# A change to a kernel

A Trainium2 kernel in raw Bass. Each change is traced through the code before it is run; then its result is given, and at the end why.

## The inputs

From the reference program:

~~~python
kernel_name = 'mk_gnn_resnorm_d4_gnn_r32_eb3e30'
~~~

The reference program's inputs, by name, type and shape:

~~~text
x: float32 [3125, 64]
src: int32 [103125]
dst: int32 [103125]
edge_attr_16: float32 [103125, 16]
edge_attr_32: float32 [103125, 32]
edge_weight1: float32 [103125, 1]
L0_gnn_globals_: float32 [1, 64]
L0_gnn_We_kernel: float32 [16, 64]
L0_gnn_We_bias: float32 [64]
L0_gnn_epsilon: float32 [1, 1]
L0_gnn_W1: float32 [128, 256]
L0_gnn_b1: float32 [256]
L0_gnn_W2: float32 [256, 64]
L0_gnn_b2: float32 [64]
L1_gnn_u: float32 [16, 1]
L1_gnn_W1: float32 [97, 128]
L1_gnn_b1: float32 [128]
L1_gnn_W2: float32 [128, 64]
L1_gnn_b2: float32 [64]
L2_gnn_Wq: float32 [64, 128]
L2_gnn_bq: float32 [128]
L2_gnn_Wk: float32 [64, 128]
L2_gnn_bk: float32 [128]
L2_gnn_Wv: float32 [64, 128]
L2_gnn_bv: float32 [128]
L2_gnn_We: float32 [32, 128]
L2_gnn_Wp: float32 [128, 64]
L2_gnn_bp: float32 [64]
L2_gnn_ln1_g: float32 [64]
L2_gnn_ln1_b: float32 [64]
L2_gnn_ln2_g: float32 [64]
L2_gnn_ln2_b: float32 [64]
L2_gnn_W1: float32 [64, 64]
L2_gnn_b1: float32 [64]
L2_gnn_W2: float32 [64, 64]
L2_gnn_b2: float32 [64]
L3_gnn_eW1: float32 [129, 128]
L3_gnn_eb1: float32 [128]
L3_gnn_eW2: float32 [128, 128]
L3_gnn_eb2: float32 [128]
L3_gnn_nW1: float32 [192, 128]
L3_gnn_nb1: float32 [128]
L3_gnn_nW2: float32 [128, 64]
L3_gnn_nb2: float32 [64]
~~~

## The kernel

This version passes the check below. Parts that the changes do not touch are left out, as marked.

~~~python
from contextlib import ExitStack
import concourse.bass as bass
from concourse import mybir
P = 128
D = 64
NODES = 3125
BLOCKS = -(-NODES // P)
NP_ = BLOCKS * P
EDGES = 103125
TPC = 4
CH = TPC * P
TILES = 808
EP = TILES * P
CHUNKS = TILES // TPC
# ... lines 15 to 21 left out
UNITS = CHUNKS // 2
RING = 4
# ... lines 24 to 31 left out
C_EYE, C_BEFORE, C_UPPER, C_IOTA, C_ONES, C_SPARE = 0, P, 2 * P, 3 * P, 4 * P, 5 * P
C_COLS = 5 * P + BLOCKS
class Step:
# ... lines 35 to 38 left out
        self.first = isinstance(i, int) and k == 0
# ... lines 40 to 44 left out
    def landed_before(self, per_step):
        return self.uses * (16 * per_step)
def wait(eng, sem, value):
    if isinstance(value, int) and value <= 0:
        return
    eng.wait_ge(sem, value)
def pipeline(eng, parts, steps=CHUNKS, ring=RING):
    lag = max(d for _, d in parts)
    head = min(ring + lag + (steps - ring - lag) % ring, steps)
    def turn(i, k):
        for part, d in parts:
            if isinstance(i, int) and not 0 <= k - d < steps:
                continue
            part(Step(i, k - d, ring))
    for k in range(head):
        turn(0, k)
    if head < steps:
        with eng.Fori(0, (steps - head) // ring, 1) as i:
            for k in range(head, head + ring):
                turn(i, k)
    for k in range(steps, steps + lag):
        turn(0, k)
def uses_of(slot, steps, ring):
    return (steps - slot - 1) // ring + 1
def program(nc, a, out):
# ... lines 70 to 83 left out
    with top:
        def sb(name, shape, dt=F32, ctx=top):
            return ctx.enter_context(nc.sbuf_tensor(name, shape, dt))
        taken_sems = []
        def sem(name):
            taken_sems.append(nc.alloc_semaphore(name=name))
            return taken_sems[-1]
# ... lines 91 to 100 left out
        before = consts[:, C_BEFORE:C_BEFORE + P]
        upper = consts[:, C_UPPER:C_UPPER + P]
        iota = consts[:, C_IOTA:C_IOTA + P]
        ones = consts[:, C_ONES:C_ONES + P]
        spare = consts[:, C_SPARE:C_SPARE + BLOCKS]
        eye_b = sb("eye_b", [P, P], BF16)
        src_i = sb("src_i", [P, TILES], I32)
        ids_s = sb("ids_s", [P, TILES], I32)
        weight_s = sb("weight_s", [P, TILES])
# ... lines 110 to 126 left out
        def bcast_mid(ap, n):
            return ap.unsqueeze(1).to_broadcast([ap.shape[0], n, ap.shape[-1]])
        def bcast_last(ap, n):
            return ap.unsqueeze(2).to_broadcast([ap.shape[0], ap.shape[1], n])
        early_ctx = ExitStack()
        early_x = sb("early_x", [P, UNITS, D], F32, early_ctx)
        sort = ExitStack()
        keys_i = sb("keys_i", [P, 2, TILES], I32, sort)
        half_i = sb("half_i", [P, 2, 2, TILES], I32, sort)
        key = sb("key", [P, TILES], F32, sort)
        lane = [sb(f"lane{k}", [P, TILES], BF16, sort) for k in "sd"]
        blk = [sb(f"blk{k}", [P, TILES], BF16, sort) for k in "sd"]
        iota_b = sb("iota_b", [P, P], BF16, sort)
        zero_b = sb("zero_b", [P, P], BF16, sort)
        near = sb("near", [P, 2, TILES], I32, sort)
        keep_d = sb("keep_d_sb", [P, TILES], BF16, sort)
        bits = sb("bits", [P, TILES], F32, sort)
        bits_b = sb("bits_b", [P, TILES], BF16, sort)
        keep1_f = sb("keep1_f", [P, TILES + BLOCKS], F32, sort)
        zero_f = sb("zero_f", [P, 1], F32, sort)
        dst_sums = sort.enter_context(nc.psum_tensor("dst_sums", [P, 512], F32))[:, 0:BLOCKS]
        def load_keys():
            loaded, split, made = sem("k_loaded"), sem("k_split"), sem("k_made")
            with nc.Block() as block:
                @block.sync
                def _(sp):
                    sp.dma_start(consts[:, :], a["consts"]).then_inc(loaded, 16)
                    sp.dma_start(keys_i[:, 0, :], a["src_cols"]).then_inc(loaded, 16)
                    sp.dma_start(keys_i[:, 1, :], a["dst_cols"]).then_inc(loaded, 16)
                    sp.dma_start(src_i[:, :], a["src_rows"]).then_inc(loaded, 16)
                    for k in range(2):
                        sp.dma_start(near[:, k, :], a["dst_after"][1 - k:EP + 1 - k].rearrange("(p f) -> p f", p=P)).then_inc(loaded, 16)
                    sp.dma_start(x[:, :, :], a["x"].rearrange("(b p) f -> p b f", p=P)).then_inc(loaded, 16)
                @block.vector
                def _(dve):
                    dve.memset(eps_col[:, :], LN_EPS)
                    dve.wait_ge(loaded, 112)
                    for k in range(2):
                        dve.tensor_scalar(half_i[:, k, 0, :], keys_i[:, k, :], P - 1, None,
                                          ALU.bitwise_and).then_inc(split, 1)
                        dve.tensor_scalar(half_i[:, k, 1, :], keys_i[:, k, :], 7, None,
                                          ALU.logical_shift_right).then_inc(split, 1)
                    dve.tensor_copy(eye_b[:, :], eye)
                    dve.tensor_copy(iota_b[:, :], iota)
                    dve.tensor_copy(key[:, :], keys_i[:, 0, :])
                    dve.wait_ge(split, 4)
                    for k in range(2):
                        dve.tensor_copy(lane[k][:, :], half_i[:, k, 0, :])
                        last = dve.tensor_copy(blk[k][:, :], half_i[:, k, 1, :])
                    last = dve.tensor_tensor(keep_d[:, :], near[:, 0, :], near[:, 1, :], ALU.is_equal)
                    last.then_inc(made, 1)
                    dve.wait_ge(made, 1)
        def source_histogram(sums):
            with ExitStack() as ctx:
                idx = sb("h_idx", [P, RING, 1], I32, ctx)
                early = sb("h_early", [P, RING, D], F32, ctx)
                idx_made, moved = sem("h_idxs"), sem("h_moved")
                got = [sem(f"h_got{s}") for s in range(RING)]
                deep = 2 * RING
                hot_lane = sb("h_lane", [P, deep, TPC, P], BF16, ctx)
                hot_blk = sb("h_blk", [P, deep, TPC, BLOCKS], BF16, ctx)
                zeroed, lanes, blks, added, final = (sem("h_" + n) for n in ("zeroed", "lanes", "blks", "added", "final"))
                with nc.Block() as block:
                    @block.vector
                    def _(dve):
# ... lines 192 to 199 stand in the diff
                                              ALU.is_equal).then_inc(blks, 1)
                        pipeline(dve, [(hot, 0)], ring=deep)
                    @block.gpsimd
                    def _(pool):
                        def gather(un):
                            wait(pool, got[un.s], un.landed_before(1))
                            pool.tensor_copy(idx[:, un.s], src_i[:, bass.ds(un.n * TPC, 1)]).then_inc(idx_made, 1)
                            wait(pool, idx_made, un.n + 1)
                            wait(pool, moved, un.n + 1 - RING)
                            hold(pool)
                            pool.indirect_dma_start(early[:, un.s, :], None, a["x"],
                                                    bass.IndirectOffsetOnAxis(idx[:, un.s, 0:1], 0)).then_inc(got[un.s], 16)
                        pipeline(pool, [(gather, 0)], UNITS, RING)
                    @block.scalar
                    def _(act):
                        def move(un):
                            wait(act, got[un.s], un.landed(1))
                            act.copy(early_x[:, bass.ds(un.n, 1), :], early[:, un.s:un.s + 1, :]).then_inc(moved, 1)
                        pipeline(act, [(move, 0)], UNITS, RING)
                        act.wait_ge(moved, UNITS)
                    @block.tensor
                    def _(pe):
                        pe.wait_ge(zeroed, 1)
                        pe.matmul(sums, zero_b[:, :], zero_b[:, 0:BLOCKS], start=True, stop=False)
                        def add(ch):
                            wait(pe, lanes, ch.n + 1)
                            wait(pe, blks, ch.n + 1)
                            for t in range(TPC):
                                mm = pe.matmul(sums, hot_lane[:, ch.s, t], hot_blk[:, ch.s, t], start=False, stop=False)
                            mm.then_inc(added, 1)
                        pipeline(pe, [(add, 0)], ring=deep)
                        pe.matmul(sums, zero_b[:, :], zero_b[:, 0:BLOCKS], start=False, stop=True).then_inc(final, 1)
                        pe.wait_ge(final, 1)
        def starts(k, sums):
            tag = "p" + "sd"[k]
            with ExitStack() as ctx:
                tot = ctx.enter_context(nc.psum_tensor(tag + "_tot", [P, 2, 64], F32))
                w = sb(tag + "_w", [P, 6, BLOCKS], F32, ctx)
                copied, prefixed, chain = sem(tag + "_copied"), sem(tag + "_prefixed"), sem(tag + "_chain")
                with nc.Block() as block:
                    @block.vector
                    def _(dve):
# ... lines 242 to 252 left out
                        link(dve.tensor_tensor_scan(incl, t0, ones[:, 0:BLOCKS], 0.0, ALU.add, ALU.mult))
# ... lines 254 to 257 left out
                        link(dve.tensor_tensor(end_i[k][:, :], t1, has[k][:, :], ALU.mult))
                        link(dve.tensor_tensor(t1, start[k][:, :], spare, ALU.subtract))
                        link(dve.tensor_tensor(t2, t1, has[k][:, :], ALU.mult))
# ... lines 261 to 263 left out
                        for j in range(1, streams):
                            border = float(j * EP // streams)
                            link(dve.tensor_scalar(t0, t1, border, None, ALU.is_gt))
                            link(dve.scalar_tensor_tensor(spans[k][:, j - 1, :], start[k][:, :], border, t0,
                                                          ALU.is_lt, ALU.mult))
                    @block.tensor
                    def _(pe):
                        pe.wait_ge(copied, 1)
                        pe.matmul(tot[:, 0, 0:BLOCKS], upper, count[k][:, :], start=True, stop=True)
                        pe.matmul(tot[:, 1, 0:BLOCKS], ones, count[k][:, :], start=True, stop=True).then_inc(prefixed, 1)
        def sort_by_source():
            with ExitStack() as ctx:
                hot_lane = sb("r_lane", [P, RING, TPC, P], BF16, ctx)
# ... lines 277 to 290 left out
                got = [bank(f"r_got{s}", ctx, P, TPC, BLOCKS) for s in range(2)]
                hot_made, eq_made, flipped, flip_copied = sem("r_hot"), sem("r_eq"), sem("r_flip"), sem("r_flipc")
                hist_made, seen_made, got_made, pick_made = sem("r_hist"), sem("r_seen"), sem("r_got"), sem("r_pick")
                place_made, place_cast, seeded = sem("r_place"), sem("r_cast"), sem("r_seeded")
                keep1_made, id_made = sem("r_keep1"), sem("r_id")
                dhot_made, dadded, final = sem("r_dhot"), sem("r_dadded"), sem("r_final")
                inited, marked, read, narrowed, written = (sem("r_" + n) for n in ("inited", "marked", "read", "narrow", "written"))
                row_in = [sem(f"r_row{s}") for s in range(RING)]
                rec_in = [sem(f"r_rec{s}") for s in range(RING)]
                sent = [sem(f"r_sent{s}") for s in range(RING)]
                with nc.Block() as block:
                    @block.sync
                    def _(sp):
# ... lines 304 to 306 left out
                        def fetch(ch):
# ... lines 308 to 312 left out
                            wait(sp, sent[ch.s], ch.landed_before(TPC))
# ... lines 314 to 323 left out
                    def _(dve):
# ... lines 325 to 328 left out
                        def hots(ch):
# ... lines 330 to 332 left out
                            dve.tensor_tensor(hot_lane[:, ch.s], bcast_mid(iota_b[:, :], TPC),
                                              bcast_last(lane[0][:, cols], P), ALU.is_equal).then_inc(hot_made, 1)
                            dve.tensor_tensor(hot_blk[:, ch.s], bcast_mid(iota_b[:, 0:BLOCKS], TPC),
                                              bcast_last(blk[0][:, cols], BLOCKS), ALU.is_equal).then_inc(hot_made, 1)
# ... lines 337 to 342 left out
                        def dst_hots(ch):
                            cols = bass.ds(ch.n * TPC, TPC)
                            wait(dve, dadded, ch.n + 1 - RING)
                            dve.tensor_tensor(dlane[:, ch.s], bcast_mid(iota_b[:, :], TPC),
                                              bcast_last(lane[1][:, cols], P), ALU.is_equal).then_inc(dhot_made, 1)
                            dve.tensor_tensor(dblk[:, ch.s], bcast_mid(iota_b[:, 0:BLOCKS], TPC),
                                              bcast_last(blk[1][:, cols], BLOCKS), ALU.is_equal).then_inc(dhot_made, 1)
                        def follow(ch):
# ... lines 351 to 353 left out
                            dve.tensor_tensor(seen[:, ch.s], hist[ch.p],
                                              bcast_mid(seen[:, ch.last, TPC - 1], TPC), ALU.add).then_inc(seen_made, 1)
                        def places(ch):
                            wait(dve, got_made, ch.n + 1)
                            wait(dve, hot_made, (ch.n + 1) * 2)
                            dve.tensor_tensor(picked[:, ch.s], got[ch.p], hot_blk[:, ch.s], ALU.mult).then_inc(pick_made, 1)
# ... lines 360 to 363 left out
                            wait(dve, sent[ch.s], ch.landed_before(TPC))
# ... lines 365 to 370 left out
                    def _(pe):
                        pe.wait_ge(seeded, 1)
                        def products(ch):
# ... lines 374 to 379 left out
                            for t in range(TPC):
                                for j in range(t + 1):
                                    mm = pe.matmul(hist[ch.p][:, t, :], hot_lane[:, ch.s, j], hot_blk[:, ch.s, j],
                                                   start=(j == 0), stop=(j == t))
                            mm.then_inc(hist_made, 1)
                        def fetch(ch):
# ... lines 386 to 388 left out
                            for t in range(TPC):
                                now = seen[:, ch.s, t - 1] if t else seen[:, ch.last, TPC - 1]
                                mm = pe.matmul(got[ch.p][:, t, :], hot_t[:, ch.s, t * P:(t + 1) * P], now,
# ... lines 392 to 399 left out
                        pipeline(pe, [(products, 0), (fetch, 1), (count_dst, 2)])
# ... lines 401 to 403 left out
                    def _(act):
                        def copy(ch):
                            wait(act, flipped, ch.n + 1)
                            wait(act, got_made, ch.n + 1 - RING)
                            act.copy(hot_t[:, ch.s], flip[ch.p]).then_inc(flip_copied, 1)
                            wait(act, sent[ch.s], ch.landed_before(TPC))
                            act.copy(rec[:, ch.s, :, RECF].bitcast(I32),
                                     keys_i[:, 1, bass.ds(ch.n * TPC, TPC)]).then_inc(id_made, 1)
                        pipeline(act, [(copy, 0)])
                    @block.gpsimd
                    def _(pool):
                        pool.wait_ge(inited, 16)
                        for b in range(BLOCKS):
                            pool.indirect_dma_start(keep_f, bass.IndirectOffsetOnAxis(mark_i[0][:, b:b + 1], 0),
                                                    zero_f[:, :], None).then_inc(marked, 16)
                        def send(ch):
                            wait(pool, place_cast, ch.n + 1)
                            wait(pool, rec_in[ch.s], ch.landed(1))
                            wait(pool, id_made, ch.n + 1)
                            hold(pool)
                            for t in range(TPC):
                                pool.indirect_dma_start(rec_s, bass.IndirectOffsetOnAxis(place_i[:, ch.s, t:t + 1], 0),
                                                        rec[:, ch.s, t, :], None).then_inc(sent[ch.s], 16)
                        pipeline(pool, [(send, 0)])
                        for s in range(RING):
                            pool.wait_ge(sent[s], uses_of(s, CHUNKS, RING) * 16 * TPC)
        def column(name, ap, ctx):
            t = sb(name, [ap.shape[0], 1], F32, ctx)
            return t, ap.rearrange("(p o) -> p o", o=1)
        def load(pairs, tag):
            done = sem(tag + "_loaded")
# ... lines 435 to 443 stand in the diff
                                        bass.IndirectOffsetOnAxis(end_i[k][:, b:b + 1], 0)).then_inc(landed[b // GB], 16)
            for s in landed:
                pool.wait_ge(s, 16 * GB)
        def no_edges(agg, k, rows=slice(0, BLOCKS)):
            return lambda dve: dve.tensor_tensor(agg[:, rows, :], agg[:, rows, :],
                                                 bcast_last(has[k][:, rows], agg.shape[2]), ALU.mult)
        class Arrival:
            def __init__(self, tag, table, k, agg, steps):
                self.table, self.k, self.agg, self.steps = table, k, agg, steps
                self.landed = [sem(f"{tag}_landed{g}") for g in range(GROUPS)]
                self.chain, self.ready = sem(tag + "_chain"), sem(tag + "_ready")
# ... lines 455 to 471 left out
        def norm(tag, src, dst, gain=None, shift=None):
            with ExitStack() as ctx:
# ... lines 474 to 476 left out
                chain, var_made, rooted = sem(tag + "_chain"), sem(tag + "_var"), sem(tag + "_root")
                with nc.Block() as block:
                    @block.vector
                    def _(dve):
# ... lines 481 to 486 left out
                        link(dve.tensor_scalar(stat[:, 1, :], stat[:, 0, :], 1.0 / D, None, ALU.mult))
                        link(dve.tensor_tensor(cent[:, :, :], src[:, :, :], bcast_last(stat[:, 1, :], D), ALU.subtract))
                        link(dve.tensor_tensor(sq[:, :, :], cent[:, :, :], cent[:, :, :], ALU.mult))
# ... lines 490 to 492 left out
                        link(dve.tensor_tensor(dst[:, :, :], cent[:, :, :], bcast_last(stat[:, 0, :], D), ALU.mult))
                        if gain is not None:
                            link(dve.tensor_tensor(dst[:, :, :], dst[:, :, :], bcast_mid(gain, BLOCKS), ALU.mult))
                            link(dve.tensor_tensor(dst[:, :, :], dst[:, :, :], bcast_mid(shift, BLOCKS), ALU.add))
                    @block.scalar
                    def _(act):
                        act.wait_ge(var_made, 1)
                        act.activation(stat[:, 3, :], stat[:, 2, :], ACT.Sqrt, bias=eps_col[:, :],
                                       scale=1.0 / D).then_inc(rooted, 1)
        def node_product(tag, src, width, w2, cols, emit, arrival=None,
                         rows=None, k=None, sparse=None, dense=None):
            with ExitStack() as ctx:
# ... lines 505 to 508 left out
                taken, flipped, copied, made, used = (sem(f"{tag}_{n}") for n in ("taken", "flipped", "copied", "made", "used"))
                with nc.Block() as block:
                    @block.scalar
                    def _(act):
                        def take(gr):
                            if arrival is not None:
                                wait(act, arrival.ready, gr.n + 1)
                            wait(act, flipped, gr.n - 1)
                            act.copy(part[:, gr.s], src[:, bass.ds(gr.n * GB, GB), 0:width]).then_inc(taken, 1)
                        def flatten(gr):
                            wait(act, flipped, gr.n + 1)
                            wait(act, made, gr.n - 1)
                            act.copy(flat[:, gr.s], flip[:, 0:GB * P]).then_inc(copied, 1)
                        pipeline(act, [(take, 0), (flatten, 0)], GROUPS, 2)
                    @block.tensor
                    def _(pe):
                        def turn(gr):
                            wait(pe, copied, gr.n)
                            wait(pe, taken, gr.n + 1)
                            hold(pe)
                            for b in range(GB):
                                mm = pe.transpose(flip[:, b * P:(b + 1) * P], part[:, gr.s, b, :], eye)
                            mm.then_inc(flipped, 1)
                        def multiply(gr):
                            wait(pe, used, gr.n)
                            wait(pe, copied, gr.n + 1)
                            hold(pe)
                            for b in range(GB):
                                mm = pe.matmul(prod[:, b, 0:cols], flat[:, gr.s, b * P:(b + 1) * P], w2, start=True, stop=True)
                            mm.then_inc(made, 1)
                        pipeline(pe, [(turn, 0), (multiply, 1)], GROUPS, 2)
                    @block.vector
                    def _(dve):
                        if arrival is not None:
                            arrival.prepare(dve)
                        def take_out(gr):
                            wait(dve, made, gr.n + 1)
                            emit(dve, gr.n, prod[:, :, 0:cols]).then_inc(used, 1)
                        pipeline(dve, [(take_out, 0)], GROUPS, 2)
                        dve.wait_ge(used, GROUPS)
                    if arrival is not None:
                        @block.gpsimd
                        def _(pool):
                            arrival.bring(pool)
                    if rows is not None:
                        scattered, stored = sem(tag + "_scattered"), sem(tag + "_stored")
                        @block.gpsimd
                        def _(pool):
                            for b in range(BLOCKS):
                                if b % GB == 0:
                                    pool.wait_ge(used, b // GB + 1)
                                pool.indirect_dma_start(sparse, bass.IndirectOffsetOnAxis(mark_i[k][:, b:b + 1], 0),
                                                        rows[:, b, 0:P], None).then_inc(scattered, 16)
                            pool.wait_ge(scattered, 16 * BLOCKS)
                        @block.sync
                        def _(sp):
                            blocks = dense.rearrange("(b p) f -> p b f", p=P)
                            for g in range(GROUPS):
                                sp.wait_ge(used, g + 1)
                                sp.dma_start(blocks[:, g * GB:(g + 1) * GB, :], rows[:, g * GB:(g + 1) * GB, P:]).then_inc(stored, 16)
                            sp.wait_ge(stored, 16 * GROUPS)
        def node_mlp(tag, parts, w2, bias1, bias2, func, dst, add, arrival=None, beside=None):
# ... lines 571 to 573 left out
            with ExitStack() as ctx:
# ... lines 575 to 584 left out
                (taken, flipped, copied, hidden, read, acted, made, used, capped, exped,
                 squared, lifted, inverted, scaled) = (sem(f"{tag}_{n}") for n in names)
                with nc.Block() as block:
                    @block.gpsimd
                    def _(pool):
                        if arrival is not None:
                            arrival.bring(pool)
                        if beside is not None:
                            beside(pool)
                    @block.scalar
                    def _(act):
                        def take(gr):
# ... lines 597 to 599 left out
                            for i, (src, w, _) in enumerate(parts):
                                act.copy(part[i][:, gr.s], src[:, bass.ds(gr.n * GB, GB), 0:w]).then_inc(taken, 1)
                        def flatten(gr):
                            wait(act, flipped, gr.n + 1)
                            wait(act, hidden, (gr.n - 1) * halves)
                            for i, (_, w, _) in enumerate(parts):
                                act.copy(flat[i][:, gr.s], flip[i][0:w, 0:GB * P]).then_inc(copied, 1)
                        def activate(gr):
                            wait(act, made, gr.n - 1)
                            for h in range(halves):
                                wait(act, hidden, gr.n * halves + (h + 1))
                                if func == "mish":
                                    wait(act, acted, (gr.n - 1) * halves)
                                    act.activation(y[:, gr.s, h], hid_ps[h][:, 0:GB * P], ACT.Identity,
                                                   bias=bias1[h]).then_inc(read, 1)
                                else:
                                    act.activation(hid[:, gr.s, h], hid_ps[h][:, 0:GB * P], func, bias=bias1[h]).then_inc(read, 1)
# ... lines 617 to 652 left out
                    def _(dve):
                        if arrival is not None:
                            arrival.prepare(dve)
                        def mish(gr):
# ... lines 657 to 661 left out
                            for h in range(halves):
# ... lines 663 to 665 left out
                                dve.scalar_tensor_tensor(q_, u_, 2.0, u_, ALU.add, ALU.mult).then_inc(squared, 1)
# ... lines 667 to 671 left out
                                dve.tensor_tensor(q_, q_, r_, ALU.mult).then_inc(scaled, 1)
                                wait(dve, scaled, n + 1)
                                wait(dve, made, gr.n - 1)
                                dve.tensor_tensor(hid[:, gr.s, h], q_, y_, ALU.mult).then_inc(acted, 1)
# ... lines 676 to 681 left out
                        dve.tensor_tensor(dst[:, :, :], dst[:, :, :], bcast_mid(bias2, BLOCKS), ALU.add).then_inc(used, 1)
                        dve.wait_ge(used, GROUPS + 1)
        def edges01():
            with ExitStack() as ctx:
                we = sb("e0_we", [32, P], F32, ctx)
                be = sb("e0_be", [P, 1], F32, ctx)
                idx = sb("e0_idx", [P, RING, 2, TPC], I32, ctx)
# ... lines 689 to 711 left out
                    def _(dve):
                        dve.memset(zero[:, :], 0.0).then_inc(zeroed, 1)
                        dve.memset(we[:, :], 0.0).then_inc(zeroed, 1)
                        dve.wait_ge(zeroed, 2)
# ... lines 716 to 722 left out
                got, in0, in1, in_keep0 = ([sem(f"e01_{n}{s}") for s in range(RING)] for n in ("got", "in0", "in1", "ik"))
# ... lines 724 to 733 left out
                with nc.Block() as block:
                    @block.gpsimd
                    def _(pool):
                        def gather(un):
                            wait(pool, got[un.s], un.landed_before(2 * TPC - 1))
                            pool.tensor_copy(idx[:, un.s], src_halves[:, :, bass.ds(un.n * TPC, TPC)]).then_inc(idx_made, 1)
                            wait(pool, idx_made, un.n + 1)
                            wait(pool, z_made, un.n + 1 - RING)
                            hold(pool)
                            for q in range(TPC):
                                for h in range(2):
                                    if (q, h) == (0, 0):
                                        continue
                                    pool.indirect_dma_start(sent_x[:, un.s, q, h, :], None, a["x"],
                                                            bass.IndirectOffsetOnAxis(idx[:, un.s, h, q:q + 1], 0)
                                                            ).then_inc(got[un.s], 16)
                        pipeline(pool, [(gather, 0)], UNITS, RING)
# ... lines 751 to 820 left out
                    def _(act):
# ... lines 822 to 847 left out
                        def bias(un):
# ... lines 849 to 865 left out
                    def _(dve):
# ... lines 867 to 876 left out
                        def mish(un):
# ... lines 878 to 881 left out
                            dve.tensor_tensor(t[:, un.p], w[:, un.p], r[:, un.p], ALU.mult).then_inc(t_made, 1)
# ... lines 883 to 885 left out
                            dve.tensor_tensor(m[:, un.p], t[:, un.p], y[:, un.s], ALU.mult).then_inc(m_made, 1)
# ... lines 887 to 890 left out
                            dve.tensor_tensor_scan(scan[:, un.p], keep0[:, un.s], m[:, un.p],
                                                   0.0 if un.first else scan[:, 1 - un.p, CH - 1:CH],
                                                   ALU.mult, ALU.add).then_inc(scanned, 1)
                        def layer1(un):
# ... lines 895 to 901 left out
                            dve.tensor_tensor_scan(sums[:, un.p], keep1[:, un.s], flat[un.p],
                                                   0.0 if un.first else sums[:, 1 - un.p, W - 1:W],
                                                   ALU.mult, ALU.add).then_inc(summed, 1)
# ... lines 905 to 910 left out
                        dve.wait_ge(ids_made, UNITS * 2)
        def edges2():
            with ExitStack() as ctx:
                we = sb("e2_we", [DE, P], F32, ctx)
                heads = sb("e2_heads", [P, P], F32, ctx)
                idx = sb("e2_idx", [P, RING, TPC], I32, ctx)
# ... lines 917 to 934 left out
                (idx_made, q_made, k_made, v_made, filled, qk_made, al_made, fresh_made, edge_made, top_made, last_made,
                 rel_made, low_made, drop_made, pr_made, fade_made, pv_made, num_made, den_made, flipped, copied) = (
                     sem("e2_s" + n) for n in names)
                got, q_in, loaded, stored = ([sem(f"e2_{n}{s}") for s in range(RING)] for n in ("got", "qi", "ld", "st_"))
                with nc.Block() as block:
                    @block.gpsimd
                    def _(pool):
                        def gather(ch):
                            wait(pool, got[ch.s], ch.landed_before(TPC))
                            pool.tensor_copy(idx[:, ch.s], src_i[:, bass.ds(ch.n * TPC, TPC)]).then_inc(idx_made, 1)
                            wait(pool, idx_made, ch.n + 1)
                            wait(pool, v_made, ch.n + 1 - RING)
                            hold(pool)
                            for t in range(TPC):
                                pool.indirect_dma_start(kv_g[:, ch.s, t, :], None, kv_tab,
                                                        bass.IndirectOffsetOnAxis(idx[:, ch.s, t:t + 1], 0)
                                                        ).then_inc(got[ch.s], 16)
                        pipeline(pool, [(gather, 0)])
# ... lines 953 to 970 left out
                    def _(pe):
# ... lines 972 to 977 left out
                        def make_qk(ch):
# ... lines 979 to 984 left out
                            wait(pe, got[ch.s], ch.landed(TPC))
# ... lines 986 to 1009 left out
                    def _(act):
                        def front(ch):
                            wait(act, loaded[ch.s], ch.landed(2))
                            wait(act, top_made, ch.n + 1 - RING)
                            act.activation(fresh[:, ch.s], keep2[:, ch.s], ACT.Copy, bias=-BIG, scale=BIG).then_inc(fresh_made, 1)
                        def weigh(ch):
                            wait(act, rel_made, ch.n + 1)
                            wait(act, pr_made, ch.n - 1)
                            act.activation(low[:, ch.p], rel[:, ch.p], ACT.Relu).then_inc(low_made, 1)
                            wait(act, fade_made, ch.n - 1)
                            act.activation(drop[:, ch.p], rel[:, ch.p], ACT.Relu, scale=-1.0).then_inc(drop_made, 1)
                            wait(act, low_made, ch.n + 1)
                            wait(act, den_made, ch.n + 1 - RING)
                            act.activation(pr[:, ch.s], low[:, ch.p], ACT.Exp, scale=-D ** -0.5).then_inc(pr_made, 1)
                            wait(act, drop_made, ch.n + 1)
                            wait(act, num_made, ch.n + 1 - RING)
                            act.activation(fade[:, ch.s], drop[:, ch.p], ACT.Exp, scale=-D ** -0.5).then_inc(fade_made, 1)
                        def store(ch):
                            wait(act, flipped, ch.n + 1)
                            wait(act, stored[ch.p], (ch.uses2) * 16)
                            act.copy(rows[:, ch.p, :, 0:P], num_p).then_inc(copied, 1)
                            act.copy(rows[:, ch.p, :, P:130], den_p[:, :, 0:D + 1:D]).then_inc(copied, 1)
# ... lines 1032 to 1038 left out
                    def _(dve):
                        dve.memset(top_end[:, 1:2], 0.0).then_inc(last_made, 1)
                        def fill(ch):
# ... lines 1042 to 1044 left out
                            dve.tensor_tensor_scan(qf[:, ch.p], keep2[:, ch.s], q_p[0],
                                                   0.0 if ch.first else qf[:, 1 - ch.p, CH - 1:CH],
                                                   ALU.mult, ALU.add).then_inc(filled, 1)
                        def multiply(ch):
# ... lines 1049 to 1051 left out
                            dve.tensor_tensor(qk[:, ch.p], qf[:, ch.p], k_p[ch.p], ALU.mult).then_inc(qk_made, 1)
# ... lines 1053 to 1070 left out
                        def sums(ch):
# ... lines 1072 to 1074 left out
                            dve.tensor_tensor(pv[:, :], pr[:, ch.s], v_p[ch.p], ALU.mult).then_inc(pv_made, 1)
# ... lines 1076 to 1078 left out
                            dve.tensor_tensor_scan(den[:, ch.p], fade[:, ch.s], pr[:, ch.s],
                                                   0.0 if ch.first else den[:, 1 - ch.p, CH - 1:CH],
                                                   ALU.mult, ALU.add).then_inc(den_made, 1)
                            wait(dve, pv_made, ch.n + 1)
                            dve.tensor_tensor_scan(num[:, ch.p], fade[:, ch.s], pv[:, :],
                                                   0.0 if ch.first else num[:, 1 - ch.p, CH - 1:CH],
                                                   ALU.mult, ALU.add).then_inc(num_made, 1)
                        pipeline(dve, [(first_max, 1), (fill, 0), (maxima, 1), (multiply, 0), (relate, 1), (sums, 2)])
        def edges3():
            with ExitStack() as ctx:
# ... lines 1089 to 1092 left out
                idx = sb("e3_idx", [P, RING, TPC], I32, ctx)
# ... lines 1094 to 1102 left out
                def cols(ap, t):
                    return tile_cols(ap[:, t // 2 * 2 * P:(t // 2 + 1) * 2 * P], t % 2, 2)
                names = ("idx", "fold", "a", "z", "af", "zs", "h1", "z2", "h2", "scan", "flip", "copy")
                (idx_made, folded, a_made, z_made, filled, zs_made, h1_made, z2_made, h2_made, scanned, flipped, copied) = (
                    sem("e3_s" + n) for n in names)
                got, a_in = ([sem(f"e3_{n}{s}") for s in range(RING)] for n in ("got", "ai"))
                kept, stored = [sem(f"e3_kp{s}") for s in range(RING)], [sem(f"e3_st{s}") for s in range(2)]
                with nc.Block() as block:
# ... lines 1111 to 1118 stand in the diff
                            for t in range(TPC):
                                pool.indirect_dma_start(b_g[:, ch.s, t, :], None, b_tab,
                                                        bass.IndirectOffsetOnAxis(idx[:, ch.s, t:t + 1], 0)
                                                        ).then_inc(got[ch.s], 16)
                        pipeline(pool, [(gather, 0)])
                    @block.sync
                    def _(sp):
                        def fetch(ch):
                            rows_ = bass.ds(ch.n * CH, CH)
                            wait(sp, a_made, ch.n + 1 - RING)
                            hold(sp)
                            sp.dma_start(a_g[:, ch.s], a_rows[rows_, :].rearrange("(u p q) f -> p u (q f)", p=P, q=2)
                                         ).then_inc(a_in[ch.s], 16)
                            wait(sp, scanned, ch.n + 1 - RING)
                            hold(sp)
                            sp.dma_start(keep3[:, ch.s], keep["s"][rows_].partition_broadcast(P)).then_inc(kept[ch.s], 16)
                        pipeline(sp, [(fetch, 0)])
                    @block.tensor
                    def _(pe):
# ... lines 1138 to 1151 left out
                        def second(ch):
# ... lines 1153 to 1155 left out
                            pe.matmul(z2[ch.p], w2[:, :], h1[:, ch.p], start=True, stop=True).then_inc(z2_made, 1)
                        def turn_out(ch):
                            wait(pe, scanned, ch.n + 1)
                            wait(pe, copied, ch.n - 1)
                            hold(pe)
                            for t in range(TPC):
                                mm = pe.transpose(back[ch.p][:, t * P:(t + 1) * P], cols(scan[:, ch.p], t), eye)
                            mm.then_inc(flipped, 1)
# ... lines 1164 to 1169 stand in the diff
                            act.activation(h1[:, ch.p], zs[:, ch.p], ACT.Silu, bias=b1[:, :]).then_inc(h1_made, 1)
                        def second(ch):
                            wait(act, z2_made, ch.n + 1)
                            wait(act, scanned, ch.n - 1)
                            act.activation(h2[:, ch.p], z2[ch.p], ACT.Silu, bias=b2[:, :]).then_inc(h2_made, 1)
                        def store(ch):
                            wait(act, flipped, ch.n + 1)
                            wait(act, stored[ch.p], ch.uses2 * 16)
                            act.copy(rows[:, ch.p].rearrange("p t f -> p (t f)"), back[ch.p]).then_inc(copied, 1)
# ... lines 1179 to 1185 stand in the diff
                    def _(dve):
                        def fold(ch):
                            wait(dve, got[ch.s], ch.landed(TPC))
                            for t in range(TPC):
                                dve.scalar_tensor_tensor(b_g[:, ch.s, t, :], w_d[:, :], weight_s[:, bass.ds(ch.n * TPC + t, 1)],
                                                         b_g[:, ch.s, t, :], ALU.mult, ALU.add).then_inc(folded, 1)
                        def fill(ch):
                            wait(dve, a_made, ch.n + 1)
# ... lines 1194 to 1196 left out
                            dve.tensor_tensor_scan(af[:, ch.p], keep3[:, ch.s], a_p[ch.p],
                                                   0.0 if ch.first else af[:, 1 - ch.p, CH - 1:CH],
                                                   ALU.mult, ALU.add).then_inc(filled, 1)
# ... lines 1200 to 1204 left out
                        def scan_(ch):
# ... lines 1206 to 1208 left out
                            dve.tensor_tensor_scan(scan[:, ch.p], keep3[:, ch.s], h2[:, ch.p],
                                                   0.0 if ch.first else scan[:, 1 - ch.p, CH - 1:CH],
                                                   ALU.mult, ALU.add).then_inc(scanned, 1)
                        pipeline(dve, [(fold, 0), (add, 1), (fill, 0), (scan_, 2)])
        def small(tag, build):
            chain = sem(tag + "_chain")
            with nc.Block() as block:
                @block.vector
                def _(dve):
                    n = 0
                    for make in build:
                        make(dve).then_inc(chain, 1)
                        n += 1
                        dve.wait_ge(chain, n)
        def bias_column(tag, w_rows, vec, base, dst, ctx):
            halves = len(dst)
            ps = ctx.enter_context(nc.psum_tensor(tag + "_ps", [P, halves], F32))
            made, added = sem(tag + "_made"), sem(tag + "_added")
            with nc.Block() as block:
                @block.tensor
                def _(pe):
                    for h in range(halves):
                        mm = pe.matmul(ps[:, h:h + 1], w_rows[:, h * P:(h + 1) * P], vec, start=True, stop=True)
                    mm.then_inc(made, 1)
                @block.vector
                def _(dve):
                    dve.wait_ge(made, 1)
                    for h in range(halves):
                        last = dve.tensor_tensor(dst[h], ps[:, h:h + 1], base[h], ALU.add)
                        last.then_inc(added, 1)
                    dve.wait_ge(added, halves)
        def nodes01():
            with ExitStack() as ctx:
# ... lines 1242 to 1285 left out
                landed1 = [sem(f"n1_landed{g}") for g in range(GROUPS)]
# ... lines 1287 to 1307 left out
        def store_rows(tag, pairs):
            done = sem(tag + "_done")
            with nc.Block() as block:
                @block.sync
                def _(sp):
                    for t, view in pairs:
                        sp.dma_start(view.rearrange("(b p) f -> p b f", p=P), t).then_inc(done, 16)
                    sp.wait_ge(done, 16 * len(pairs))
        def tables2():
            with ExitStack() as ctx:
# ... lines 1318 to 1320 left out
                bias = sb("t2_bias", [P, 3 * P], F32, ctx)
                qkv = sb("t2_qkv", [P, BLOCKS, 3 * P], F32, ctx)
                pairs = [(g[:, :], a["L2_ln1_g"].partition_broadcast(P)), (b[:, :], a["L2_ln1_b"].partition_broadcast(P))]
# ... lines 1324 to 1442 left out
~~~

## The check

Each version is built for the chip and then run in the instruction-level simulator with its race detector on. The run must end, and the outputs must be finite and agree with the reference within bounds. A version can fail by a data race, a semaphore race, a deadlock, NaN or inf, wrong values, a read of memory that it has not written, or a refusal by the build. The simulator fills memory that was never written with NaN and refuses most reads of bytes that still belong to an earlier tile. The race detector takes semaphore waits and drains, with what follows from them, as order. Queue order serves between TensorE's matmuls and transposes, except in the row-tile case below; on another engine it does not order a compute instruction's write after an earlier compute instruction's read, whatever the distance. It also counts as data races, when nothing orders them, two engines on one PSUM bank and 32-partition quadrant, reads included; two matmuls from different row tiles of one tiling mode into one bank and quadrant; and two Pool instructions in which different Q7 cores both read or both write the same 16 partitions, the cores being counted from each operand's start partition. A wait on an engine's compute instruction covers its earlier compute instructions. Most reads of SBUF or PSUM bytes last written under another tensor's name are refused, padding included.

## Change 1, to the kernel above

~~~diff
--- before.py
+++ after.py
@@ -192,8 +192,8 @@
                         dve.memset(zero_b[:, :], 0.0).then_inc(zeroed, 1)
                         def hot(ch):
                             wait(dve, added, ch.n + 1 - deep)
-                            dve.tensor_tensor(hot_lane[:, ch.s], bcast_mid(iota_b[:, :], TPC),
-                                              bcast_last(lane[0][:, bass.ds(ch.n * TPC, TPC)], P),
+                            dve.tensor_tensor(hot_lane[:, ch.s, 0:TPC - 1], bcast_mid(iota_b[:, :], TPC - 1),
+                                              bcast_last(lane[0][:, bass.ds(ch.n * TPC, TPC - 1)], P),
                                               ALU.is_equal).then_inc(lanes, 1)
                             dve.tensor_tensor(hot_blk[:, ch.s], bcast_mid(iota_b[:, 0:BLOCKS], TPC),
                                               bcast_last(blk[0][:, bass.ds(ch.n * TPC, TPC)], BLOCKS),
@@ -435,9 +435,13 @@
             with nc.Block() as block:
                 @block.sync
                 def _(sp):
-                    for t, view in pairs:
+                    for t, view in pairs[0::2]:
                         sp.dma_start(t, view).then_inc(done, 16)
                     sp.wait_ge(done, 16 * len(pairs))
+                @block.scalar
+                def _(act):
+                    for t, view in pairs[1::2]:
+                        act.dma_start(t, view).then_inc(done, 16)
         def take_ends(pool, table, k, agg, landed):
             for b in range(BLOCKS):
                 pool.indirect_dma_start(agg[:, b, :], None, table,
@@ -1111,8 +1115,6 @@
                     @block.gpsimd
                     def _(pool):
                         def gather(ch):
-                            wait(pool, got[ch.s], ch.landed_before(TPC))
-                            pool.tensor_copy(idx[:, ch.s], ids_s[:, bass.ds(ch.n * TPC, TPC)]).then_inc(idx_made, 1)
                             wait(pool, idx_made, ch.n + 1)
                             wait(pool, z_made, ch.n + 1 - RING)
                             hold(pool)
@@ -1164,6 +1166,9 @@
                         pipeline(pe, [(turn_a, 0), (turn_b, 0), (second, 1), (turn_out, 2)])
                     @block.scalar
                     def _(act):
+                        def index(ch):
+                            wait(act, got[ch.s], ch.landed_before(TPC))
+                            act.copy(idx[:, ch.s], ids_s[:, bass.ds(ch.n * TPC, TPC)]).then_inc(idx_made, 1)
                         def first(ch):
                             wait(act, zs_made, ch.n + 1)
                             wait(act, z2_made, ch.n - 1)
@@ -1179,7 +1184,7 @@
                             wait(act, copied, ch.n + 1)
                             act.dma_start(run3[bass.ds(ch.n * CH, CH), :].rearrange("(u p q) f -> p u (q f)", p=P, q=2),
                                           rows[:, ch.p]).then_inc(stored[ch.p], 16)
-                        pipeline(act, [(first, 1), (second, 1), (store, 2)])
+                        pipeline(act, [(index, 0), (first, 3), (second, 3), (store, 4)])
                         for s in range(2):
                             act.wait_ge(stored[s], uses_of(s, CHUNKS, 2) * 16)
                     @block.vector
~~~

### Trace

1. The hunks, in diff order.
 - Hunk 1, `source_histogram`, `hot`: the write to `hot_lane[:, ch.s]` ([P, 4, P] BF16) becomes a write to `hot_lane[:, ch.s, 0:TPC - 1]` ([P, 3, P]), with `lane[0]` read over 3 columns. Semaphore `lanes`. `hot_blk` is unchanged.
 - Hunk 2, `load`: the even pairs stay on sync, the odd pairs move to a new scalar block. Semaphore `done`.
 - Hunk 3, `edges3`, pool `gather`: the wait on `got[ch.s]` and the `tensor_copy` into `idx` are removed.
 - Hunk 4, `edges3`, scalar: a new `index` does that wait and copy, incrementing `idx_made`.
 - Hunk 5, the scalar pipeline goes from distances 1, 1, 2 to 0, 3, 3, 4.

2. Hunk 1, shapes. `TPC = 4`, so the output is `hot_lane[:, ch.s, 0:3]`, [128, 3, 128]. The first input is `bcast_mid(iota_b[:, :], 3)`, [128, 3, 128]; the second is `bcast_last(lane[0][:, bass.ds(ch.n * 4, 3)], P)`, [128, 3, 128]. All agree, and all are BF16 in SBUF, legal for VectorE. The column start is `ch.n * 4`: chunk 0 reads columns 0 to 2, chunk 100 reads 400 to 402, chunk 201 reads 804 to 806. All are inside 808 columns. Nothing here gives the build a reason to refuse.

3. Hunk 1, coverage. Does anything read the fourth tile of a slot? The TensorE part is `for t in range(TPC): mm = pe.matmul(sums, hot_lane[:, ch.s, t], hot_blk[:, ch.s, t], start=False, stop=False)`. Here t runs over 0, 1, 2, 3.
 - Chunk 0: slot 0 of `deep = 8`. VectorE writes `hot_lane[:, 0, 0:3]`, TensorE reads `hot_lane[:, 0, 3]`.
 - Chunk 7: slot 7, tiles 0 to 2 written, tile 3 read.
 - Chunk 100: slot 4, again tiles 0 to 2 written.
 - Chunk 201: slot 1, the same.
 Tile 3 is 128 BF16 elements, 256 bytes per partition, in each of 8 slots.

4. Who else could write those bytes under the name `h_lane`? The tensor is made inside the function by `sb("h_lane", [P, deep, TPC, P], BF16, ctx)`. The printed instructions that touch it are `hot` and the matmul. Lines 192 to 199 stand in the diff except for their beginning; the visible memset there is `dve.memset(zero_b[:, :], 0.0)`, for another tensor. The pool block writes `idx` and `early`; the scalar block writes `early_x`. The `pe.wait_ge(zeroed, 1)` wait is met by an increment tied to the `zero_b` memset. So no printed line writes tile 3 of any slot.

5. Do the semaphores hold the matmul back? `wait(pe, lanes, ch.n + 1)` gets one increment per chunk from the three-tile write, so 1 for chunk 0, and `blks` gets one too. The wait passes and TensorE proceeds to t = 3 of chunk 0. `hot_blk[:, 0, 3]` is written, so that moving operand is good, but the stationary operand is not. The counts are intact, so the kernel does not stall there: it reaches a read of bytes that it has not written. If an earlier tensor had owned those bytes, the read would be refused as another tensor's data; if none had, the bytes are unwritten fill. Both are the same kind of read fault. Were the read let through, NaN would enter `sums`, since a matmul multiplies every lane; that is the consequence rather than the first event.

6. Hunk 2, count. `done` gets 16 per pair: for 2 pairs sync gives 16 and scalar gives 16, and `sp.wait_ge(done, 16 * len(pairs))` asks 32. For 3 pairs: 32 + 16 = 48. For 1 pair the scalar slice is empty, and 16 suffices. Can partial increments of different DMAs meet the wait early? The Trainium skill's page "DMA: Bandwidth & Descriptors" warns that two DMAs in flight sharing one semaphore can fill each other's count. The wait here asks the complete total, which no subset of the increments reaches. Both queues are HWDGE issuers, and the moves are plain loads. The scalar block has no wait of its own, but sync's wait covers its transfers. This closes on the full total.

7. Hunks 3 and 4, the `idx` handoff. Scalar: `wait(act, got[ch.s], ch.landed_before(TPC))`, then `act.copy(idx[:, ch.s], ids_s[...]).then_inc(idx_made, 1)`. Pool: `wait(pool, idx_made, ch.n + 1)`.
 - Chunk 0: no landed wait, `idx_made` 1, pool gathers 4 tiles, `got[0]` reaches 64.
 - Chunk 4, slot 0: scalar waits `got[0]` for 64, so the indices of chunk 0 have been consumed before the overwrite. Pool needs `idx_made` 5.
 - Chunk 201, slot 1: 50 earlier uses, the wait is for 3200; `idx_made` 202.
 Pool's dropped wait on `got` is implied through `idx_made`. Reuse of `b_g` stays guarded by `wait(pool, z_made, ch.n + 1 - RING)`. Both copy operands are I32 in SBUF. ScalarE computes in fp32, which holds node indices below 2^24 exactly; the passing sort also copies I32 on scalar.

8. Hunk 5, deadlock question. At turn k scalar runs index(k), first(k-3), second(k-3), store(k-4). Turn 4: index(4) needs gather(0) landed, which needs only index(0), done at turn 0, and no `z_made`. Turn 8: index(8) needs gather(4), which waits `z_made` 1, the product of chunk 0. TensorE makes it without any `first` result. Then first(1) has run at turn 4.
 TensorE turn 2 issues the turn_a and turn_b parts of chunk 2, second(1), turn_out(0). Its gather index came at scalar turn 2; h1 of chunk 1 comes at scalar turn 4, ahead of store(0) in the same turn. So the flip that store(0) waits for can happen. VectorE turn 2 runs fold(2), add(1), fill(2), scan_(0), with h2 of chunk 0 from scalar turn 3. No cycle appears in the printed lines.

9. Loop bounds for hunk 5. Lag is 4, so head = 4 + 4 + (202 - 8) % 4 = 10, and 192 remain, which is 48 trips of 4. The tail runs k = 202 to 205: index is skipped at 202 and above, first and second end at 204, store ends at 205 with chunk 201. Total increments per slot are unchanged, so the final `stored` waits agree.

10. Weighing. The loads and the `edges3` move close on their counts. The narrowed write in hunk 1 does not: the fourth tile of every slot is read by `pe.matmul` with no writer, from the first chunk and on every schedule, long before `edges3`. The forecast is a read of unwritten memory at t = 3 of chunk 0 in the source histogram; NaN in `sums` is the nearest alternative reading of the same fault.

Verdict before the run: it reads memory that it has not written, or goes out of bounds (chance of passing: 2 in 100).

### Result

The version read memory that it had not written, or went out of bounds.

~~~text
RuntimeError: Attempt to read data for sbuf tensor h_lane (id: 43) accessed memory that's uninitialized
~~~

## Trying a fix

Steps 3 to 5 found it: the message's `h_lane` is `hot_lane`, whose tile 3 the matmul at `t = 3` reads without a writer. The id 43 is only the tensor's number. A repair must write all `TPC` tiles, so the narrowed operands in `hot` regain full width.

~~~diff
--- before.py
+++ after.py
@@ -193,6 +193,6 @@
                         def hot(ch):
                             wait(dve, added, ch.n + 1 - deep)
-                            dve.tensor_tensor(hot_lane[:, ch.s, 0:TPC - 1], bcast_mid(iota_b[:, :], TPC - 1),
-                                              bcast_last(lane[0][:, bass.ds(ch.n * TPC, TPC - 1)], P),
+                            dve.tensor_tensor(hot_lane[:, ch.s], bcast_mid(iota_b[:, :], TPC),
+                                              bcast_last(lane[0][:, bass.ds(ch.n * TPC, TPC)], P),
                                               ALU.is_equal).then_inc(lanes, 1)
                             dve.tensor_tensor(hot_blk[:, ch.s], bcast_mid(iota_b[:, 0:BLOCKS], TPC),
~~~

With four tiles written before `lanes` rises, every stationary operand is defined and every edge counted; no semaphore count or allocation changes. The remaining risk is what the early stop hid: the split `load` and the scalar `index`. The former waits for the full total; in the latter, `got` orders slot reuse, and distances 3, 3, 4 leave no cycle in the printed lines. Left-out waits in `edges3` keep some doubt. Chance of passing: 90 in 100.

The patched version passed the check.

The run confirms that the full-width write in `hot` cures the fault, and that the version passes with the split `load` and the `edges3` moves in place; it was not run on a chip. The patch gives up all of the change to `hot`, which is back to its earlier form. The other hunks passed only together, so no one of them is proven alone. The forecast's doubt about left-out waits in `edges3` did not show in the simulator.

## Why change 1 failed

The rule is the check's: a version can fail by a read of memory that it has not written. Before the change, one VectorE instruction wrote all `TPC` tiles of a slot before it raised `lanes`, so `wait(pe, lanes, ch.n + 1)` covered every tile that the loop reads. `lanes` counts completed instructions, not the bytes that they wrote.

By the code, a chip would be harmed: leftover SBUF bytes would serve as the stationary operand and corrupt the source counts (not run).

The trace in hindsight. Steps 3 to 5 decided it. Step 4 is false in "stand in the diff except for their beginning": the first hunk prints all eight lines, 192 to 199, starting with the `zero_b` memset, which makes its conclusion firmer. Step 10's "long before `edges3`" rests on the calls in left-out lines. The message reports uninitialized memory in `h_lane`, which fits the second of the two cases that step 5 left open; it names no tile, and it is the code that shows tile 3 to be the one without a writer. The failing run did not settle the `load` and `edges3` edits; the patched version keeps them unchanged and passes, so the simulator accepts them together. The trace named no second fault, and none showed.

To carry over. When a change narrows a write, check that everything a consumer reads still has a writer and that the read is ordered after that writer; an unchanged semaphore count does not show it.
